# A change to a kernel

A Trainium2 kernel in raw Bass. Each change is traced through the code before it is run; then its result is given, and at the end why.

## The inputs

From the reference program:

~~~python
kernel_name = 'mk_decoder_preln_d1_seqx_r4_f9e012'
~~~

The reference program's inputs, by name, type and shape:

~~~text
x: float32 [1, 2048, 256]
ctx_1024: float32 [1, 1601, 256]
mask_BxSxS2_bf1: bool [1, 2048, 1601]
L0_attn_Wq: float32 [256, 256]
L0_attn_bq: float32 [256]
L0_attn_Wv: float32 [256, 256]
L0_attn_bv: float32 [256]
L0_attn_anomaly_matrix: float32 [256, 256]
L0_xattn_Wq: float32 [256, 256]
L0_xattn_Wkv: float32 [256, 512]
L0_xattn_Wo: float32 [256, 256]
L0_ffn_W1: float32 [4, 256, 1024]
L0_ffn_b1: float32 [4, 1024]
L0_ffn_W2: float32 [4, 1024, 256]
L0_ffn_b2: float32 [4, 256]
L0_ffn_Wg: float32 [256, 4]
L0_ffn_bg: float32 [4]
~~~

## The kernel

This version passes the check below. Parts that the changes do not touch are left out, as marked.

~~~python
from contextlib import ExitStack
import numpy as np
import concourse.bass as bass
from concourse import mybir
ALU = mybir.AluOpType
ACT = mybir.ActivationFunctionType
AX = mybir.AxisListType
F32 = mybir.dt.float32
F32R = mybir.dt.float32r
F16 = mybir.dt.float16
BF16 = mybir.dt.bfloat16
U8 = mybir.dt.uint8
I32 = mybir.dt.int32
U32 = mybir.dt.uint32
P = 128
N = 2048
D = 256
C = D // P
T = N // P
M = 1601
H = 4
HD = D // H
KB = 402
MP = 4 * KB
MC = -(-M // P)
MLAST = M - (MC - 1) * P
NB = N // 512
# ... lines 28 to 30 left out
EPS = 1e-5
# ... lines 32 to 36 left out
REC = D + 4
BLOCKS = T + E - 1
XROWS = SPARE + E * P
V_TOP = 4096.0
RING = 4
NOBODY = 65536.0
LOOP = False
DBG = False
def split_groups(h):
# ... lines 46 to 60 stand in the diff
    return 0 <= j - stage_of(use) < T
def previous_use(use, j):
    k = USES.index(use)
    bank = k % 2
    for back in range(3):
        order = USES[:k] if back == 0 else USES
        for at in range(len(order) - 1, -1, -1):
            if at % 2 == bank and active(USES[at], j - back):
                return USES[at], back
    return None, 0
def build(nc, io):
    with ExitStack() as ctx:
        emit(nc, io, ctx)
def emit(nc, io, ctx):
    def sb(name, shape, dt, on=None):
        return (on or ctx).enter_context(nc.sbuf_tensor(name, shape, dt))
    def sem(name):
        return ctx.enter_context(nc.semaphore(name))
# ... lines 79 to 81 left out
    flip = ctx.enter_context(nc.psum_tensor("flip", [P, 2, 512], F32))
    self_out = ctx.enter_context(nc.psum_tensor("self_out", [P, 512], F32))
    cross_out = ctx.enter_context(nc.psum_tensor("cross_out", [P, 512], F32))
# ... lines 85 to 88 left out
    minus_half = sb("minus_half", [P, T], F32)
# ... lines 90 to 97 left out
    wq_cross = sb("wq_cross", [P, 2, C, D], F32R)
# ... lines 99 to 162 left out
    x_tile = sb("x_tile", [P, D], F32, loop)
# ... lines 164 to 166 left out
    exp_cross = sb("exp_cross", [P, 2, MP], F32, loop)
    ps_self = sb("ps_self", [P, 2, 2, 512], F32R, loop)
    ps_cross = sb("ps_cross", [P, 2, 2, 512], F16, loop)
    x1 = sb("x1", [P, D], F32, loop)
    x1_old = sb("x1_old", [P, D], F32, loop)
    xn = sb("xn", [P, D], F32, loop)
    xt = sb("xt", [P, 2, C, P], F32R, loop)
    qs = sb("qs", [P, H, 2, HD], F32R, loop)
    qt = sb("qt", [P, H, P], F32R, loop)
    o_sum = sb("o_sum", [P, H, HD], F32, loop)
    o_tile = sb("o_tile", [P, D], F32, loop)
    ot = sb("ot", [P, 2, C, P], F32R, loop)
    record = sb("record", [P, REC], F32, loop)
    xn3 = sb("xn3", [P, D], F32, loop)
    x3t = sb("x3t", [P, C, P], F32, loop)
    pads = sb("pads", [P, REC], F32, loop)
    bs1 = sb("bs1", [P, 6], F32, loop)
    mv1 = sb("mv1", [P, 2], F32, loop)
    rs1 = sb("rs1", [P, 2], F32, loop)
    bs3 = sb("bs3", [P, 6], F32, loop)
    mv3 = sb("mv3", [P, 2], F32, loop)
    rs3 = sb("rs3", [P, 2], F32, loop)
    norm_col = sb("norm_col", [P, 1], F32, loop)
    smax = sb("smax", [P, NB], F32, loop)
    sneg = sb("sneg", [P, 1], F32, loop)
    sden = sb("sden", [P, 1], F32, loop)
    scoef = sb("scoef", [P, 2], F32, loop)
    xneg = sb("xneg", [P, 2, 2], F32, loop)
    xden = sb("xden", [P, H], F32, loop)
# ... lines 196 to 245 left out
    x_loaded = sem("x_loaded")
    mask_loaded = sem("mask_loaded")
    scores_ready = sem("scores_ready")
    max_part = sem("max_part")
# ... lines 250 to 254 left out
    s_used = sem("s_used")
    norm_ready = sem("norm_ready")
    coef_step = sem("coef_step")
    x1_ready = sem("x1_ready")
    stats1 = sem("stats1")
    rstd1 = sem("rstd1")
    xn_ready = sem("xn_ready")
    xn_flipped = sem("xn_flipped")
    xt_hi = sem("xt_hi")
    xt_lo = sem("xt_lo")
    q_ready = sem("q_ready")
    qs_hi = sem("qs_hi")
    qs_lo = sem("qs_lo")
    q_flipped = sem("q_flipped")
    qt_ready = sem("qt_ready")
    bias_ready = sem("bias_ready")
    xs_ready = sem("xs_ready")
    xmax_a = sem("xmax_a")
    xmax = sem("xmax")
    xexp = sem("xexp")
# ... lines 275 to 277 left out
    x_used = sem("x_used")
    o_summed = sem("o_summed")
    o_step = sem("o_step")
    o_ready = sem("o_ready")
    o_flipped = sem("o_flipped")
    ot_hi = sem("ot_hi")
    ot_lo = sem("ot_lo")
# ... lines 285 to 290 stand in the diff
    rstd3 = sem("rstd3")
    xn3_ready = sem("xn3_ready")
    x3_flipped = sem("x3_flipped")
    x3t_ready = sem("x3t_ready")
    gate_ready = sem("gate_ready")
    logits_ready = sem("logits_ready")
    gate_step = sem("gate_step")
    onehot_ready = sem("onehot_ready")
    rank_ready = sem("rank_ready")
# ... lines 300 to 302 left out
    dest_ready = sem("dest_ready")
    token_set = sem("token_set")
    token_next = sem("token_next")
    routed = sem("routed")
    s_pads = sem("s_pads")
    s_pad_ok = sem("s_pad_ok")
    s_dbg = sem("s_dbg")
# ... lines 310 to 351 left out
    def bank(use):
        return USES.index(use) % 2
# ... lines 354 to 378 left out
    def _(sp):
# ... lines 380 to 392 left out
        wkv = io["Wkv"].rearrange("(c p) n -> p c n", p=P)
        sp.dma_start(w2_raw[:, 0, :, :], wkv[:, :, 0:D]).then_inc(s_w2, 16)
        sp.dma_start(w2_raw[:, 1, :, :], wkv[:, :, D:2 * D]).then_inc(s_w2, 16)
        sp.dma_start(w2_raw[:, 2, :, :], io["xWq"].rearrange("(c p) n -> p c n", p=P)).then_inc(s_w2, 16)
        sp.dma_start(w2_raw[:, 3, :, :], io["Wo"].rearrange("(c p) n -> p c n", p=P)).then_inc(s_w2, 16)
        ctx_v = io["ctxT"].rearrange("(c p) m -> p c m", p=P)
# ... lines 399 to 404 left out
        def loads_a(t):
            sp.dma_start(u_tile[:, :, :].bitcast(F32), u_dram[bass.ds(t, 1), :, :, :].rearrange("a p c s -> p (a c) s")).then_inc(u_loaded, 16)
        def loads_x(t):
            sp.dma_start(x_tile[:, :], io["x"][bass.ds(t * P, P), :]).then_inc(x_loaded, 16)
        def loads_m(t):
            sp.dma_start(mask_tile[:, :], io["mask"][bass.ds(t * P, P), :]).then_inc(mask_loaded, 16)
        loads_a(0)
# ... lines 412 to 430 stand in the diff
        for n in range(2 * E):
            e = n % E
            if n >= 2:
                sp.wait_ge(w_hi, n - 1)
                sp.wait_ge(w_lo, n - 1)
            if n < E:
                sp.dma_start(w_stage[:, n % 2, :].rearrange("p (c n) -> p c n", c=C),
                             io["W1"][e].rearrange("(c p) n -> p c n", p=P)).then_inc(w_loaded[n % 2], 16)
            else:
                sp.dma_start(w_stage[:, n % 2, :].rearrange("p (c n) -> p c n", c=FC),
                             io["W2"][e].rearrange("(c p) n -> p c n", p=P)).then_inc(w_loaded[n % 2], 16)
            if n == 1:
                sp.dma_start(b1_row[:, :], bass.AP(io["b1"].tensor, 0, [[0, P], [1, E * DF]])).then_inc(b_loaded, 16)
                sp.dma_start(b2_row[:, :], bass.AP(io["b2"].tensor, 0, [[0, P], [1, E * D]])).then_inc(b_loaded, 16)
# ... lines 445 to 463 left out
    def _(pool):
# ... lines 465 to 492 left out
        pool.tensor_tensor(lnw[:, 1, :], lnw[:, 0, :], minus_half[:, :], ALU.pow).then_inc(s_ln, 1)
        pool.tensor_tensor(lnw[:, 2, :], mv_pro[:, :, 1], plus_half[:, :], ALU.pow).then_inc(s_ln, 1)
# ... lines 495 to 498 left out
        pool.partition_all_reduce(v_max[:, 1:2], v_max[:, 0:1], P, bass.bass_isa.ReduceOp.max).then_inc(s_vall, 1)
        pool.wait_ge(s_pro1, 6)
        pool.memset(mask_bias[:, M:MP], PAD_BIAS).then_inc(s_pads, 1)
        pool.memset(pads[:, :], 0.0).then_inc(s_pads, 1)
        pool.wait_ge(s_pads, 2)
        pool.memset(pads[:, D:REC], NOBODY).then_inc(s_pads, 1)
        pool.memset(record[:, D + 1:REC], 0.0).then_inc(s_pads, 1)
        pool.wait_ge(s_pads, 4)
        for n in range(E):
# ... lines 508 to 549 stand in the diff
        for e in range(E):
            pool.wait_ge(pad_dest_i, 1)
            pool.indirect_dma_start(out=rows_dram[:, :], out_offset=bass.IndirectOffsetOnAxis(ap=pad_i[:, e:e + 1], axis=0),
                                    in_=pads[:, :], in_offset=None).then_inc(pads_out, 16)
        def blocks(b, k):
            def norm(b, k):
                pool.wait_ge(f_eps, b + 1)
                pool.tensor_tensor(rs_f[:, 1:2], rs_f[:, 0:1], minus_half[:, 0:1], ALU.pow).then_inc(f_rstd, 1)
# ... lines 558 to 560 left out
                pool.wait_ge(s_pads, 4)
# ... lines 562 to 579 left out
    def _(pe):
        def three(out, lhs, rhs, first=True, last=True):
            n = 0
            for c in range(C):
                for a, b in ((0, 0), (0, 1), (1, 0)):
                    mm = pe.matmul(out, lhs(a, c), rhs(b, c), start=(n == 0 and first), stop=(n == 3 * C - 1 and last))
                    n += 1
            return mm
# ... lines 588 to 639 left out
        def self_scores(j, k, n):
            if n == 0:
                pe.wait_ge(u_loaded, 16 * (j + 1))
            if k >= 2:
                pe.wait_ge(xmax_a if n < 2 else xmax, 4 * (j - 1))
            elif k == 1:
                pe.wait_ge(self_exp, 1)
            three(scores[:, n, :], lambda a, c: u_tile[:, a * C + c, :],
                  lambda b, c: keys_self[:, b, c, n * 512:(n + 1) * 512]).then_inc(scores_ready, 1)
        def self_flip(j, k, g):
            use = ("s", g)
            if g == 0:
                pe.wait_ge(self_exp, j + 1)
            wait_bank(use, j, k)
            for n in range(4):
                m = 4 * g + n
                tr = pe.transpose(flip[:, bank(use), n * P:(n + 1) * P], exp_self[:, m * P:(m + 1) * P], ident[:, :])
            tr.then_inc(s_flipped, 1)
        def self_values(j, k, g):
            pe.wait_ge(s_lo, 4 * j + g + 1)
            if g == 0 and k >= 1:
                pe.wait_ge(x1_ready, j)
            for n in range(4):
                m = 4 * g + n
                for a, b in ((0, 0), (0, 1), (1, 0)):
# ... lines 665 to 683 stand in the diff
            if g == 0:
                pe.wait_ge(xexp, 4 * t + h + 1)
            wait_bank(use, j, k)
            for n, m in enumerate(XG[g]):
                rows = P if m < MC - 1 else MLAST
                tr = pe.transpose(flip[0:rows, bank(use), n * P:(n + 1) * P], exp_cross[:, h % 2, m * P:m * P + rows], ident[:, :])
            tr.then_inc(x_flipped, 1)
        def cross_values(j, k, h, g):
            t = j - stage_of(("x", h, g))
            pe.wait_ge(x_lo, 16 * t + 4 * h + g + 1)
            if h == 0 and g == 0 and k >= 2:
                pe.wait_ge(o_summed, t)
            for n, m in enumerate(XG[g]):
                rows = P if m < MC - 1 else MLAST
                pe.matmul(cross_out[:, h * P:(h + 1) * P], ps_cross[0:rows, g % 2, 0, n * P:(n + 1) * P],
                          vals_cross[0:rows, m, h, :, :], start=(m == 0), stop=False, skip_group_check=True)
                mm = pe.matmul(cross_out[:, h * P:h * P + HD], ps_cross[0:rows, g % 2, 1, n * P:(n + 1) * P],
                               vals_cross[0:rows, m, h, 0, :], start=False, stop=(m == MC - 1), skip_group_check=True)
            mm.then_inc(x_used, 1)
        def small(use, j, k, ready, value, filled, work):
            pe.wait_ge(ready, value)
            wait_bank(use, j, k)
            work(flip[:, bank(use), :]).then_inc(filled, 1)
        def flip_row(src):
            def work(out):
                for c in range(C):
                    tr = pe.transpose(out[:, c * P:(c + 1) * P], src[:, c * P:(c + 1) * P], ident[:, :])
                return tr
            return work
        def flip_queries(out):
            for h in range(H):
                tr = pe.transpose(out[:, h * P:(h + 1) * P], qs[:, h, :, :].bitcast(F32), ident[:, :])
            return tr
        def gate(out):
            for c in range(C):
                mm = pe.matmul(out[:, 0:E], x3t[:, c, :], wg[:, c, :], start=(c == 0), stop=(c == C - 1))
            return mm
        def rank(out):
            pe.matmul(out[:, 0:E], below[:, :], onehot16[:, :], start=True, stop=True)
# ... lines 723 to 782 stand in the diff
        def flip_x(b, k):
            pe.wait_ge(f_xn, b + 1)
            for c in range(C):
                tr = pe.transpose(self_out[:, c * P:(c + 1) * P], xn_f[:, c * P:(c + 1) * P], ident[:, :])
            tr.then_inc(f_x_flipped, 1)
        def blocks(b, k):
            if k == 0:
                flip_x(0, 0)
            if k >= 1:
                for n in range(2):
                    pe.wait_ge(f_gelu, 2 * (b - 1) + n + 1)
                    for c in range(4):
                        f = 4 * n + c
                        tr = pe.transpose(flip[:, n, c * P:(c + 1) * P], hidden[:, f * P:(f + 1) * P], ident[:, :])
                    tr.then_inc(f_h_flipped, 1)
            if k < BLOCKS:
# ... lines 799 to 801 left out
                off = pe.value_load(table[0:1, 1, bass.ds(b, 1)], min_val=0, max_val=(E - 1) * DF)
# ... lines 803 to 807 left out
            if k >= 1:
# ... lines 809 to 813 left out
                for f in range(FC):
                    if f % 4 == 0:
                        pe.wait_ge(f_ht_lo, 2 * (b - 1) + f // 4 + 1)
                    for a, p in ((0, 0), (0, 1), (1, 0)):
                        mm = pe.matmul(cross_out[:, 0:D], ht[:, a, f, :], w2s[:, p, f, bass.ds(off2, D)],
# ... lines 819 to 822 left out
    def _(act):
        def copy(out, in_, **kw):
            return act.activation(out, in_, ACT.Copy, **kw)
# ... lines 826 to 828 left out
        for g in range(GROUPS):
# ... lines 830 to 835 left out
            for o in range(C):
                act.wait_ge(s_q, C * g + o + 1)
                act.activation(keys_self[:, 0, o, g * 512:(g + 1) * 512], scores[:, o, :], ACT.Identity,
                               bias=bq_col[:, o:o + 1]).then_inc(s_qhi, 1)
# ... lines 840 to 842 left out
            for o in range(C):
# ... lines 844 to 847 left out
                act.activation(u_out[:, :, o, :], out[:, :].rearrange("p (t s) -> p t s", t=4), ACT.Copy,
                               scale=1.0 / 16.0).then_inc(s_uhi, 1)
# ... lines 850 to 873 left out
        for m in range(MC):
            act.activation(vals_cross[:, m, :, 0, :], v_f32[:, m, :].rearrange("p (h d) -> p h d", h=H), ACT.Copy,
                           scale=v_scale[:, 0:1]).then_inc(s_vxhi, 1)
        act.wait_ge(s_vxlo, MC)
        act.wait_ge(s_klo, 4 * H)
        copy(barrier[:, 2:3], ident[:, 0:1]).then_inc(s_pro1, 1)
        act.wait_ge(s_pro1, 6)
        def cross_hi(j, k, h, g):
            use = ("x", h, g)
            t = j - stage_of(use)
            act.wait_ge(x_flipped, 16 * t + 4 * h + g + 1)
            if h + g + k > 3 + 0:
                pass
            w = len(XG[g]) * P
            rows = P if g < NG - 1 else MLAST
            if not (k == 1 and h == 0 and g < 2):
                act.wait_ge(x_used, 16 * t + 4 * h + g - 1)
            copy(ps_cross[0:rows, g % 2, 0, 0:w], flip[0:rows, bank(use), 0:w]).then_inc(x_hi, 1)
        def self_hi(j, k, g):
            act.wait_ge(s_flipped, 4 * j + g + 1)
            if not (k == 0 and g < 2):
                act.wait_ge(s_used, 4 * j + g - 1)
            copy(ps_self[:, g % 2, 0, :], flip[:, bank(("s", g)), :]).then_inc(s_hi, 1)
# ... lines 897 to 915 stand in the diff
                act.activation(qt[:, :, :], flip[:, bank(("qs",)), :].rearrange("p (h s) -> p h s", h=H), ACT.Copy,
                               scale=HD ** -0.5).then_inc(qt_ready, 1)
            if a:
                act.wait_ge(self_max, j + 1)
                if k >= 1:
                    act.wait_ge(s_used, 4 * j)
                    act.wait_ge(x1_ready, j)
# ... lines 923 to 950 stand in the diff
        copy(barrier[:, 0:1], ident[:, 0:1]).then_inc(attention_done, 1)
        act.wait_ge(attention_done, 3)
        for n in range(2 * E):
            e = n % E
            act.wait_ge(w_loaded[n % 2], 16 * (n // 2 + 1))
            if n < E:
                copy(w1s[:, 0, :, e * DF:(e + 1) * DF], w_stage[:, n % 2, :].rearrange("p (c n) -> p c n", c=C)).then_inc(w_hi, 1)
            else:
                copy(w2s[:, 0, :, e * D:(e + 1) * D], w_stage[:, n % 2, :].rearrange("p (c n) -> p c n", c=FC)).then_inc(w_hi, 1)
        def blocks(b, k):
            def x_hi_f(b):
                act.wait_ge(f_x_flipped, b + 1)
                copy(xt_f[:, 0, :, :], self_out[:, 0:D].rearrange("p (c s) -> p c s", c=C)).then_inc(f_xt_hi, 1)
# ... lines 964 to 983 left out
    def _(dve):
        def low(out, full, hi):
            return dve.tensor_tensor(out, full, hi, ALU.subtract)
# ... lines 987 to 1080 left out
        def cross_lo(j, k, h, g):
            use = ("x", h, g)
            t = j - stage_of(use)
            w = len(XG[g]) * P
            rows = P if g < NG - 1 else MLAST
            dve.wait_ge(x_hi, 16 * t + 4 * h + g + 1)
            low(ps_cross[0:rows, g % 2, 1, 0:w], flip[0:rows, bank(use), 0:w], ps_cross[0:rows, g % 2, 0, 0:w]).then_inc(x_lo, 1)
        def self_lo(j, k, g):
            dve.wait_ge(s_hi, 4 * j + g + 1)
            low(ps_self[:, g % 2, 1, :], flip[:, bank(("s", g)), :], ps_self[:, g % 2, 0, :].bitcast(F32)).then_inc(s_lo, 1)
        def part_max(j, k, n):
            dve.wait_ge(scores_ready, 4 * j + n + 1)
            dve.tensor_reduce(smax[:, n:n + 1], scores[:, n, :], AX.X, ALU.max).then_inc(max_part, 1)
        def cross_max(j, k, h, half):
            dve.wait_ge(xs_ready, 8 * (j - 1) + 2 * h + half + 1)
            if half == 0:
                if h == 0:
                    dve.wait_ge(bias_ready, j)
                if h >= 2 or k >= 2:
                    dve.wait_ge(x_flipped, 16 * (j - 1) + 4 * (h - 1))
            else:
                dve.wait_ge(xmax_a, 4 * (j - 1) + h + 1)
            cols = slice(2 * half * KB, 2 * (half + 1) * KB)
            dve.tensor_tensor_reduce(exp_cross[:, h % 2, cols].rearrange("p (n s) -> p n s", n=2),
                                     scores[:, 2 * half:2 * half + 2, 0:KB],
                                     mask_bias[:, cols].rearrange("p (n s) -> p n s", n=2), -1.0,
                                     xneg[:, h % 2, 0:1] if half else MAX_CAP, ALU.add, ALU.min,
# ... lines 1108 to 1208 stand in the diff
                g[0] += 1
                op.then_inc(gate_step, 1)
                dve.wait_ge(gate_step, 6 * (j - 2) + g[0])
            dve.wait_ge(gate_ready, j - 1)
            dve.tensor_tensor(logits[:, :], flip[:, bank(("gate",)), 0:E], bg_row[:, :], ALU.add).then_inc(logits_ready, 1)
            dve.wait_ge(logits_ready, j - 1)
            step(dve.tensor_reduce(gsc[:, 0, 0:1], logits[:, :], AX.X, ALU.max))
            step(dve.scalar_tensor_tensor(out=gsc[:, 1, :], in0=logits[:, :], scalar=gsc[:, 0, 0:1], in1=expert_w[:, :],
                                          op0=ALU.is_equal, op1=ALU.mult))
            step(dve.tensor_reduce(gsc[:, 2, 0:1], gsc[:, 1, :], AX.X, ALU.max))
            step(dve.tensor_scalar(gsc[:, 3, 0:1], gsc[:, 2, 0:1], 0.0, float(E), ALU.is_equal, ALU.mult))
            step(dve.tensor_tensor(gsc[:, 4, 0:1], gsc[:, 3, 0:1], gsc[:, 2, 0:1], ALU.add))
            step(dve.tensor_scalar(onehot[:, :], expert_w[:, :], gsc[:, 4, 0:1], None, ALU.is_equal))
            if k > 2:
                dve.wait_ge(rank_ready, j - 2)
            dve.tensor_copy(onehot16[:, :], onehot[:, :]).then_inc(onehot_ready, 1)
        def ranks(j, k):
            dve.wait_ge(rank_ready, j - 1)
            dve.tensor_tensor(rank_e[:, :], flip[:, bank(("rank",)), 0:E], seen[:, :], ALU.add).then_inc(rank_added, 1)
            dve.wait_ge(rank_added, j - 1)
            dve.tensor_tensor(seen[:, :], flip[:, bank(("rank",)), E:2 * E], seen[:, :], ALU.add).then_inc(rank_used, 1)
            dve.tensor_tensor_reduce(gsc[:, 5, :], rank_e[:, :], onehot[:, :], 1.0, 0.0, ALU.mult, ALU.add,
                                     dest[:, 0:1]).then_inc(dest_step, 1)
            dve.wait_ge(dest_step, j - 1)
            if k > 2:
                dve.wait_ge(routed, 16 * (j - 2))
            dve.tensor_copy(dest_i[:, :], dest[:, :]).then_inc(dest_ready, 1)
# ... lines 1236 to 1246 left out
        def step(op):
# ... lines 1248 to 1261 left out
        step(dve.scalar_tensor_tensor(out=tab[:, 2, :], in0=tab[:, 0, :], scalar=float(REGION), in1=block_no[:, 1, :],
                                      op0=ALU.mult, op1=ALU.add))
        step(dve.scalar_tensor_tensor(out=tab[:, 3, :], in0=tab[:, 1, :], scalar=-float(P), in1=tab[:, 2, :],
                                      op0=ALU.mult, op1=ALU.add))
# ... lines 1266 to 1372 left out
    arrays, io = {}, {}
    for name, a in laid_out.items():
        arrays[name] = _np.ascontiguousarray(a)
        io[name] = nc.dram_tensor(name, arrays[name].shape, _mybir.dt.from_np(arrays[name].dtype), kind="ExternalInput").ap()
# ... lines 1377 to 1380 left out
~~~

## The check

Each version is built for the chip and then run in the instruction-level simulator with its race detector on. The run must end, and the outputs must be finite and agree with the reference within bounds. A version can fail by a data race, a semaphore race, a deadlock, NaN or inf, wrong values, a read of memory that it has not written, or a refusal by the build. The simulator fills memory that was never written with NaN and refuses most reads of bytes that still belong to an earlier tile. The race detector takes semaphore waits and drains, with what follows from them, as order. Queue order serves between TensorE's matmuls and transposes, except in the row-tile case below; on another engine it does not order a compute instruction's write after an earlier compute instruction's read, whatever the distance. It also counts as data races, when nothing orders them, two engines on one PSUM bank and 32-partition quadrant, reads included; two matmuls from different row tiles of one tiling mode into one bank and quadrant; and two Pool instructions in which different Q7 cores both read or both write the same 16 partitions, the cores being counted from each operand's start partition. A wait on an engine's compute instruction covers its earlier compute instructions. Most reads of SBUF or PSUM bytes last written under another tensor's name are refused, padding included.

## Change 1, to the kernel above

~~~diff
--- before.py
+++ after.py
@@ -46,15 +46,15 @@
     return [range(g, min(g + 4, MC)) for g in range(0, MC, 4)]
 XG = split_groups(0)
 NG = len(XG)
-USES = ([("x", 3, 0), ("x", 3, 1), ("xn",), ("x", 3, 2), ("x", 3, 3), ("xq",), ("qs",), ("o",), ("wo",)]
-        + [("s", 0), ("x3",), ("s", 1), ("x", 0, 0), ("x", 0, 1), ("x", 0, 2), ("x", 0, 3), ("gate",)]
-        + [("s", 2), ("x", 1, 0), ("x", 1, 1), ("x", 1, 2), ("x", 1, 3), ("rank",)]
-        + [("s", 3), ("x", 2, 0), ("x", 2, 1), ("x", 2, 2), ("x", 2, 3)])
+STEPS = ([("x", 2, 2), ("x", 2, 3)] + [("x", 3, g) for g in range(4)] + [("s", g) for g in range(4)]
+         + [("x", h, g) for h in (0, 1) for g in range(4)] + [("x", 2, 0), ("x", 2, 1)])
+SMALL = {4: ("qs",), 8: ("o",), 10: ("wo",), 13: ("xn",), 14: ("x3",), 15: ("xq",), 16: ("gate",), 19: ("rank",)}
+USES = [use for n, step in enumerate(STEPS) for use in ([step, SMALL[n]] if n in SMALL else [step])]
 assert len(USES) % 2 == 0
 def stage_of(use):
-    if use[0] == "s":
+    if use[0] in ("s", "xn", "xq"):
         return 0
-    if use[0] in ("xn", "xq", "qs") or (use[0] == "x" and use[1] < 3):
+    if use[0] == "qs" or (use[0] == "x" and (use[1] < 2 or use[1:] in ((2, 0), (2, 1)))):
         return 1
     return 2
 def active(use, j):
@@ -285,6 +285,7 @@
     wo_ready = sem("wo_ready")
     x2_ready = sem("x2_ready")
     x1_copied = sem("x1_copied")
+    record_filled = sem("record_filled")
     stats3 = sem("stats3")
     mean1 = sem("mean1")
     mean3 = sem("mean3")
@@ -412,19 +413,14 @@
         loads_x(0)
         loads_m(0)
         def body(j, k):
+            if 1 <= k <= T - 1:
+                sp.wait_ge(bias_ready, j)
+                loads_m(j)
             if k < T - 1:
                 sp.wait_ge(scores_ready, 4 * j + 4)
                 loads_a(j + 1)
-            if 1 <= k <= T - 1:
-                sp.wait_ge(x1_ready, j)
-                loads_x(j)
-            if 1 <= k <= T - 1:
-                sp.wait_ge(bias_ready, j)
-                loads_m(j)
-            if DBG and k >= 2:
-                sp.wait_ge(dest_ready, j - 1)
-                sp.wait_ge(token_set, j - 1)
-                sp.dma_start(io["dbg"][bass.ds((j - 2) * P, P), :], record[:, :]).then_inc(s_dbg, 16)
+                sp.wait_ge(x1_ready, j + 1)
+                loads_x(j + 1)
         run_pipeline(sp, body)
         sp.wait_ge(attention_done, 3)
         sp.wait_ge(routed, 16 * T)
@@ -508,42 +504,43 @@
             pool.dma_start(rows_dram[SPARE + n * P:SPARE + (n + 1) * P, :], pads[:, :]).then_inc(s_pad_ok, 16)
         def body(j, k):
             a, b, c = k < T, 1 <= k <= T, k >= 2
-            if b:
-                pool.wait_ge(stats1, 2 * j)
-                pool.tensor_tensor(rs1[:, 1:2], rs1[:, 0:1], minus_half[:, 0:1], ALU.pow).then_inc(rstd1, 1)
+            if c:
+                if k > 2:
+                    pool.wait_ge(routed, 16 * (j - 2))
+                pool.wait_ge(x1_copied, j - 1)
+                pool.wait_ge(s_pads, 4)
+                pool.tensor_copy(record[:, 0:D], x1_old[:, :]).then_inc(record_filled, 1)
+            if b:
+                if c:
+                    pool.wait_ge(record_filled, j - 1)
+                pool.wait_ge(x1_ready, j)
+                pool.wait_ge(s_pads, 4)
+                pool.tensor_copy(x1_old[:, :], x1[:, :]).then_inc(x1_copied, 1)
                 if c:
                     pool.wait_ge(xmax, 4 * (j - 1))
                 pool.wait_ge(mask_loaded, 16 * j)
-                pool.wait_ge(s_pads, 1)
+                pool.wait_ge(s_pads, 4)
                 pool.tensor_scalar(mask_bias[:, 0:M], mask_tile[:, :], -1.0, MASKED, ALU.add, ALU.mult).then_inc(bias_ready, 1)
             if a:
                 if b:
                     pool.wait_ge(coef_step, 2 * j)
-                pool.wait_ge(s_pads, 1)
+                pool.wait_ge(s_pads, 4)
                 pool.tensor_copy(norm_col[:, :], norms[:, bass.ds(j, 1)]).then_inc(norm_ready, 1)
+                pool.wait_ge(stats1, 2 * j + 2)
+                pool.tensor_tensor(rs1[:, 1:2], rs1[:, 0:1], minus_half[:, 0:1], ALU.pow).then_inc(rstd1, 1)
             if c:
                 pool.wait_ge(stats3, 2 * (j - 1))
                 pool.tensor_tensor(rs3[:, 1:2], rs3[:, 0:1], minus_half[:, 0:1], ALU.pow).then_inc(rstd3, 1)
-            if b:
-                if c:
-                    pool.wait_ge(x2_ready, j - 1)
-                pool.wait_ge(x1_ready, j)
-                pool.wait_ge(s_pads, 1)
-                pool.tensor_copy(x1_old[:, :], x1[:, :]).then_inc(x1_copied, 1)
-            if c:
                 if k > 2:
                     pool.wait_ge(token_next, j - 2)
-                    pool.wait_ge(routed, 16 * (j - 2))
-                pool.wait_ge(s_pads, 1)
+                pool.wait_ge(s_pads, 4)
                 pool.tensor_copy(record[:, D:D + 1], token[:, :]).then_inc(token_set, 1)
                 pool.wait_ge(token_set, j - 1)
-                pool.wait_ge(s_pads, 1)
+                pool.wait_ge(s_pads, 4)
                 pool.tensor_scalar(token[:, :], token[:, :], float(P), 1.0, ALU.add, ALU.mult).then_inc(token_next, 1)
                 pool.wait_ge(x2_ready, j - 1)
                 pool.wait_ge(dest_ready, j - 1)
-                if DBG:
-                    pool.wait_ge(s_dbg, 16 * (j - 1))
-                pool.wait_ge(s_pads, 1)
+                pool.wait_ge(s_pads, 4)
                 pool.indirect_dma_start(out=rows_dram[:, :], out_offset=bass.IndirectOffsetOnAxis(ap=dest_i[:, 0:1], axis=0),
                                         in_=record[:, :], in_offset=None).then_inc(routed, 16)
         run_pipeline(pool, body)
@@ -665,19 +662,18 @@
                     mm = pe.matmul(self_out[:, 0:D], ps_self[:, g % 2, a, n * P:(n + 1) * P], vals_self[:, m, b, :],
                                    start=(m == 0 and a == 0 and b == 0), stop=(m == T - 1 and a == 1))
             mm.then_inc(s_used, 1)
-        def cross_scores(j, k, h):
-            if h == 0:
+        def cross_scores(j, k, h, half):
+            if h == 0 and half == 0:
                 pe.wait_ge(qt_ready, j)
                 if k < T:
                     pe.wait_ge(self_exp, j + 1)
-            for n in range(4):
-                if h > 0 or k >= T:
-                    pe.wait_ge(xmax_a if n < 2 else xmax, 4 * (j - 1) + h)
+            if h > 0 or k >= T:
+                pe.wait_ge(xmax if half else xmax_a, 4 * (j - 1) + h)
+            for n in (2 * half, 2 * half + 1):
                 for part in range(2):
                     mm = pe.matmul(scores[:, n, 0:KB], qt[:, h, :], keys_cross[:, part, h, n * KB:(n + 1) * KB],
                                    start=(part == 0), stop=(part == 1))
-                if n % 2:
-                    mm.then_inc(xs_ready, 1)
+            mm.then_inc(xs_ready, 1)
         def cross_flip(j, k, h, g):
             use = ("x", h, g)
             t = j - stage_of(use)
@@ -723,60 +719,104 @@
             return pe.matmul(out[:, E:2 * E], ones[:, :], onehot16[:, :], start=True, stop=True)
         def body(j, k):
             a, b, c = k < T, 1 <= k <= T, k >= 2
+            if c:
+                cross_flip(j, k, 2, 2)
             if a:
                 self_scores(j, k, 0)
             if c:
+                cross_values(j, k, 2, 1)
+                cross_flip(j, k, 2, 3)
+            if a:
+                self_scores(j, k, 1)
+            if c:
+                cross_values(j, k, 2, 2)
                 cross_flip(j, k, 3, 0)
+            if a:
+                self_scores(j, k, 2)
+            if c:
+                cross_values(j, k, 2, 3)
                 cross_flip(j, k, 3, 1)
             if a:
-                self_scores(j, k, 1)
-            if b:
-                small(("xn",), j, k, xn_ready, j, xn_flipped, flip_row(xn))
+                self_scores(j, k, 3)
             if c:
                 cross_values(j, k, 3, 0)
                 cross_flip(j, k, 3, 2)
+            if b:
+                small(("qs",), j, k, qs_lo, j, q_flipped, flip_queries)
+            if c:
                 cross_values(j, k, 3, 1)
                 cross_flip(j, k, 3, 3)
-            if b:
-                small(("xq",), j, k, xt_lo, j, q_ready,
-                      lambda out: three(out[:, 0:D], lambda a, c: xt[:, a, c, :], lambda b, c: wq_cross[:, b, c, :]))
-            if a:
-                self_scores(j, k, 2)
-            if c:
                 cross_values(j, k, 3, 2)
+            if a:
+                self_flip(j, k, 0)
+            if b:
+                cross_scores(j, k, 0, 0)
+            if c:
                 cross_values(j, k, 3, 3)
-            if b:
-                small(("qs",), j, k, qs_lo, j, q_flipped, flip_queries)
-            if a:
-                self_scores(j, k, 3)
+            if a:
+                self_flip(j, k, 1)
+            if b:
+                cross_scores(j, k, 0, 1)
+            if a:
+                self_values(j, k, 0)
+                self_flip(j, k, 2)
             if c:
                 small(("o",), j, k, o_ready, j - 1, o_flipped, flip_row(o_tile))
+            if b:
+                cross_scores(j, k, 1, 0)
+            if a:
+                self_values(j, k, 1)
+                self_flip(j, k, 3)
+            if b:
+                cross_scores(j, k, 1, 1)
+            if a:
+                self_values(j, k, 2)
+            if b:
+                cross_flip(j, k, 0, 0)
+            if c:
                 small(("wo",), j, k, ot_lo, j - 1, wo_ready,
                       lambda out: three(out[:, 0:D], lambda a, c: ot[:, a, c, :], lambda b, c: wo_cross[:, b, c, :]))
-            for h in range(H):
-                if a:
-                    self_flip(j, k, h)
-                if b:
-                    cross_scores(j, k, h)
-                if h == 0 and c:
-                    small(("x3",), j, k, xn3_ready, j - 1, x3_flipped, flip_row(xn3))
-                if h and b:
-                    cross_flip(j, k, h - 1, 0)
-                if a:
-                    self_values(j, k, h)
-                if h and b:
-                    cross_flip(j, k, h - 1, 1)
-                    cross_values(j, k, h - 1, 0)
-                    cross_flip(j, k, h - 1, 2)
-                    cross_values(j, k, h - 1, 1)
-                    cross_flip(j, k, h - 1, 3)
-                if h == 1 and c:
-                    small(("gate",), j, k, x3t_ready, j - 1, gate_ready, gate)
-                if h == 2 and c:
-                    small(("rank",), j, k, onehot_ready, j - 1, rank_ready, rank)
-                if h and b:
-                    cross_values(j, k, h - 1, 2)
-                    cross_values(j, k, h - 1, 3)
+            if a:
+                self_values(j, k, 3)
+            if b:
+                cross_flip(j, k, 0, 1)
+                cross_values(j, k, 0, 0)
+                cross_flip(j, k, 0, 2)
+                cross_scores(j, k, 2, 0)
+                cross_values(j, k, 0, 1)
+                cross_flip(j, k, 0, 3)
+                cross_scores(j, k, 2, 1)
+            if a:
+                small(("xn",), j, k, xn_ready, j + 1, xn_flipped, flip_row(xn))
+            if b:
+                cross_values(j, k, 0, 2)
+                cross_flip(j, k, 1, 0)
+            if c:
+                small(("x3",), j, k, xn3_ready, j - 1, x3_flipped, flip_row(xn3))
+            if b:
+                cross_values(j, k, 0, 3)
+                cross_flip(j, k, 1, 1)
+            if a:
+                small(("xq",), j, k, xt_lo, j + 1, q_ready,
+                      lambda out: three(out[:, 0:D], lambda a, c: xt[:, a, c, :], lambda b, c: wq_cross[:, b, c, :]))
+            if b:
+                cross_values(j, k, 1, 0)
+                cross_flip(j, k, 1, 2)
+                cross_scores(j, k, 3, 0)
+            if c:
+                small(("gate",), j, k, x3t_ready, j - 1, gate_ready, gate)
+            if b:
+                cross_values(j, k, 1, 1)
+                cross_flip(j, k, 1, 3)
+                cross_scores(j, k, 3, 1)
+                cross_values(j, k, 1, 2)
+                cross_flip(j, k, 2, 0)
+                cross_values(j, k, 1, 3)
+                cross_flip(j, k, 2, 1)
+            if c:
+                small(("rank",), j, k, onehot_ready, j - 1, rank_ready, rank)
+            if b:
+                cross_values(j, k, 2, 0)
         run_pipeline(pe, body)
         pe.wait_ge(x2_ready, T)
         pe.wait_ge(table_ready, 3)
@@ -897,19 +937,12 @@
         def body(j, k):
             a, b, c = k < T, 1 <= k <= T, k >= 2
             if c:
+                cross_hi(j, k, 2, 2)
+                cross_hi(j, k, 2, 3)
                 cross_hi(j, k, 3, 0)
                 cross_hi(j, k, 3, 1)
-            if b:
-                act.wait_ge(xn_flipped, j)
-                copy(xt[:, 0, :, :], flip[:, bank(("xn",)), 0:D].rearrange("p (c s) -> p c s", c=C)).then_inc(xt_hi, 1)
-            if c:
                 cross_hi(j, k, 3, 2)
-                cross_hi(j, k, 3, 3)
-            if b:
-                act.wait_ge(q_ready, j)
-                if k >= 2:
-                    act.wait_ge(q_flipped, j - 1)
-                copy(qs[:, :, 0, :], flip[:, bank(("xq",)), 0:D].rearrange("p (h d) -> p h d", h=H)).then_inc(qs_hi, 1)
+            if b:
                 act.wait_ge(q_flipped, j)
                 if k >= 2:
                     act.wait_ge(xs_ready, 8 * (j - 1))
@@ -923,28 +956,54 @@
                 act.activation(exp_self[:, :].rearrange("p (n s) -> p n s", n=NB), scores[:, :, :], ACT.Exp,
                                bias=sneg[:, 0:1], accum_out=sden[:, 0:1]).then_inc(self_exp, 1)
             if c:
+                cross_hi(j, k, 3, 3)
+            if a:
+                self_hi(j, k, 0)
+                self_hi(j, k, 1)
+                self_hi(j, k, 2)
+            if c:
                 act.wait_ge(o_flipped, j - 1)
                 copy(ot[:, 0, :, :], flip[:, bank(("o",)), 0:D].rearrange("p (c s) -> p c s", c=C)).then_inc(ot_hi, 1)
-            for h in range(H):
-                if a:
-                    self_hi(j, k, h)
-                if h == 0 and c:
-                    act.wait_ge(x3_flipped, j - 1)
-                    if k > 2:
-                        act.wait_ge(gate_ready, j - 2)
-                    copy(x3t[:, :, :], flip[:, bank(("x3",)), 0:D].rearrange("p (c s) -> p c s", c=C)).then_inc(x3t_ready, 1)
-                if h and b:
-                    cross_hi(j, k, h - 1, 0)
-                    cross_hi(j, k, h - 1, 1)
-                    cross_hi(j, k, h - 1, 2)
-                if h and b:
-                    cross_hi(j, k, h - 1, 3)
-                if b:
-                    act.wait_ge(xmax, 4 * (j - 1) + h + 1)
-                    if h == 0 and c:
-                        act.wait_ge(o_step, 2 * (j - 1))
-                    act.activation(exp_cross[:, h % 2, :], exp_cross[:, h % 2, :], ACT.Exp, bias=xneg[:, h % 2, 1:2],
-                                   scale=-1.0, accum_out=xden[:, h:h + 1]).then_inc(xexp, 1)
+            if b:
+                cross_exp(j, k, 0)
+            if a:
+                self_hi(j, k, 3)
+            if b:
+                cross_hi(j, k, 0, 0)
+                cross_exp(j, k, 1)
+                cross_hi(j, k, 0, 1)
+                cross_hi(j, k, 0, 2)
+                cross_hi(j, k, 0, 3)
+            if a:
+                act.wait_ge(xn_flipped, j + 1)
+                copy(xt[:, 0, :, :], flip[:, bank(("xn",)), 0:D].rearrange("p (c s) -> p c s", c=C)).then_inc(xt_hi, 1)
+            if b:
+                cross_hi(j, k, 1, 0)
+            if c:
+                act.wait_ge(x3_flipped, j - 1)
+                if k > 2:
+                    act.wait_ge(gate_ready, j - 2)
+                copy(x3t[:, :, :], flip[:, bank(("x3",)), 0:D].rearrange("p (c s) -> p c s", c=C)).then_inc(x3t_ready, 1)
+            if b:
+                cross_exp(j, k, 2)
+                cross_hi(j, k, 1, 1)
+            if a:
+                act.wait_ge(q_ready, j + 1)
+                if k >= 1:
+                    act.wait_ge(q_flipped, j)
+                copy(qs[:, :, 0, :], flip[:, bank(("xq",)), 0:D].rearrange("p (h d) -> p h d", h=H)).then_inc(qs_hi, 1)
+            if b:
+                cross_hi(j, k, 1, 2)
+                cross_hi(j, k, 1, 3)
+                cross_hi(j, k, 2, 0)
+                cross_hi(j, k, 2, 1)
+                cross_exp(j, k, 3)
+        def cross_exp(j, k, h):
+            act.wait_ge(xmax, 4 * (j - 1) + h + 1)
+            if h == 0 and k >= 2:
+                act.wait_ge(o_step, 2 * (j - 1))
+            act.activation(exp_cross[:, h % 2, :], exp_cross[:, h % 2, :], ACT.Exp, bias=xneg[:, h % 2, 1:2],
+                           scale=-1.0, accum_out=xden[:, h:h + 1]).then_inc(xexp, 1)
         run_pipeline(act, body)
         act.wait_ge(s_used, 4 * T)
         act.wait_ge(x_used, 16 * T)
@@ -1108,101 +1167,130 @@
                                      xneg[:, h % 2, half:half + 1]).then_inc(xmax if half else xmax_a, 1)
         def body(j, k):
             a, b, c = k < T, 1 <= k <= T, k >= 2
-            if b:
-                dve.wait_ge(self_exp, j)
-                dve.reciprocal(scoef[:, 0:1], sden[:, 0:1]).then_inc(coef_step, 1)
-                dve.wait_ge(coef_step, 2 * j - 1)
-                dve.wait_ge(norm_ready, j)
-                dve.tensor_tensor(scoef[:, 1:2], scoef[:, 0:1], norm_col[:, :], ALU.mult).then_inc(coef_step, 1)
-                dve.wait_ge(coef_step, 2 * j)
-                dve.wait_ge(s_used, 4 * j)
-                dve.wait_ge(x_loaded, 16 * j)
-                if k >= 2:
-                    dve.wait_ge(x1_copied, j - 1)
-                dve.scalar_tensor_tensor(out=x1[:, :], in0=self_out[:, 0:D], scalar=scoef[:, 1:2], in1=x_tile[:, :],
-                                         op0=ALU.mult, op1=ALU.add).then_inc(x1_ready, 1)
-                dve.wait_ge(x1_ready, j)
-                dve.bn_stats(bs1[:, :], x1[:, :]).then_inc(stats1, 1)
+            if c:
+                cross_lo(j, k, 2, 2)
+            if a:
+                part_max(j, k, 0)
+            if c:
+                cross_lo(j, k, 2, 3)
+            if a:
+                part_max(j, k, 1)
             if c:
                 cross_lo(j, k, 3, 0)
-            if b:
-                dve.wait_ge(stats1, 2 * j - 1)
-                dve.bn_aggr(mv1[:, :], bs1[:, :]).then_inc(mean1, 1)
-                dve.wait_ge(mean1, j)
-                dve.tensor_scalar(rs1[:, 0:1], mv1[:, 1:2], EPS, None, ALU.add).then_inc(stats1, 1)
-            if a:
-                part_max(j, k, 0)
+            if a:
+                part_max(j, k, 2)
             if c:
                 cross_lo(j, k, 3, 1)
-            if b:
-                dve.wait_ge(rstd1, j)
-                dve.tensor_scalar(xn[:, :], x1[:, :], mv1[:, 0:1], rs1[:, 1:2], ALU.subtract, ALU.mult).then_inc(xn_ready, 1)
-            if a:
-                part_max(j, k, 1)
-            if b:
-                dve.wait_ge(xt_hi, j)
-                low(xt[:, 1, :, :], flip[:, bank(("xn",)), 0:D].rearrange("p (c s) -> p c s", c=C),
-                    xt[:, 0, :, :].bitcast(F32)).then_inc(xt_lo, 1)
+            if a:
+                part_max(j, k, 3)
+                dve.wait_ge(max_part, 4 * j + 4)
+                dve.tensor_reduce(sneg[:, 0:1], smax[:, :], AX.X, ALU.max, negate=True).then_inc(self_max, 1)
             if c:
                 cross_lo(j, k, 3, 2)
                 cross_lo(j, k, 3, 3)
-            if b:
-                dve.wait_ge(qs_hi, j)
-                low(qs[:, :, 1, :], flip[:, bank(("xq",)), 0:D].rearrange("p (h d) -> p h d", h=H),
-                    qs[:, :, 0, :].bitcast(F32)).then_inc(qs_lo, 1)
-            if a:
-                part_max(j, k, 2)
-            if c:
-                dve.wait_ge(x_used, 16 * (j - 1))
-                dve.tensor_reduce(o_sum[:, :, :], cross_out[:, :].rearrange("p (h two d) -> p h d two", h=H, two=2),
-                                  AX.X, ALU.add).then_inc(o_summed, 1)
+            if a:
+                self_lo(j, k, 0)
+            if c:
                 dve.wait_ge(xexp, 4 * (j - 1))
                 dve.reciprocal(xcoef[:, 0, :], xden[:, :]).then_inc(o_step, 1)
                 dve.wait_ge(o_step, 2 * (j - 1) - 1)
                 dve.tensor_scalar(xcoef[:, 1, :], xcoef[:, 0, :], v_scale[:, 1:2], None, ALU.mult).then_inc(o_step, 1)
+                dve.wait_ge(x_used, 16 * (j - 1))
+                dve.tensor_reduce(o_sum[:, :, :], cross_out[:, :].rearrange("p (h two d) -> p h d two", h=H, two=2),
+                                  AX.X, ALU.add).then_inc(o_summed, 1)
                 dve.wait_ge(o_step, 2 * (j - 1))
                 dve.wait_ge(o_summed, j - 1)
                 dve.tensor_tensor(o_tile[:, :].rearrange("p (h d) -> p h d", h=H), o_sum[:, :, :],
                                   xcoef[:, 1, :].unsqueeze(2).broadcast_to([P, H, HD]), ALU.mult).then_inc(o_ready, 1)
             if a:
-                part_max(j, k, 3)
-                dve.wait_ge(max_part, 4 * j + 4)
-                dve.tensor_reduce(sneg[:, 0:1], smax[:, :], AX.X, ALU.max, negate=True).then_inc(self_max, 1)
+                self_lo(j, k, 1)
+            if b:
+                cross_max(j, k, 0, 0)
+            if a:
+                self_lo(j, k, 2)
+            if b:
+                cross_max(j, k, 0, 1)
             if c:
                 dve.wait_ge(ot_hi, j - 1)
                 low(ot[:, 1, :, :], flip[:, bank(("o",)), 0:D].rearrange("p (c s) -> p c s", c=C),
                     ot[:, 0, :, :].bitcast(F32)).then_inc(ot_lo, 1)
+            if b:
+                cross_max(j, k, 1, 0)
+            if a:
+                self_lo(j, k, 3)
+                dve.reciprocal(scoef[:, 0:1], sden[:, 0:1]).then_inc(coef_step, 1)
+                dve.wait_ge(coef_step, 2 * j + 1)
+                dve.wait_ge(norm_ready, j + 1)
+                dve.tensor_tensor(scoef[:, 1:2], scoef[:, 0:1], norm_col[:, :], ALU.mult).then_inc(coef_step, 1)
+            if b:
+                cross_max(j, k, 1, 1)
+                cross_lo(j, k, 0, 0)
+            if c:
                 dve.wait_ge(wo_ready, j - 1)
-                dve.wait_ge(x1_copied, j - 1)
-                if k > 2:
-                    dve.wait_ge(routed, 16 * (j - 2))
-                dve.tensor_tensor(record[:, 0:D], flip[:, bank(("wo",)), 0:D], x1_old[:, :], ALU.add).then_inc(x2_ready, 1)
+                dve.wait_ge(record_filled, j - 1)
+                dve.tensor_tensor(record[:, 0:D], flip[:, bank(("wo",)), 0:D], record[:, 0:D], ALU.add).then_inc(x2_ready, 1)
+            if a:
+                dve.wait_ge(coef_step, 2 * j + 2)
+                dve.wait_ge(s_used, 4 * j + 4)
+                dve.wait_ge(x_loaded, 16 * (j + 1))
+                if k >= 1:
+                    dve.wait_ge(x1_copied, j)
+                dve.scalar_tensor_tensor(out=x1[:, :], in0=self_out[:, 0:D], scalar=scoef[:, 1:2], in1=x_tile[:, :],
+                                         op0=ALU.mult, op1=ALU.add).then_inc(x1_ready, 1)
+                dve.wait_ge(x1_ready, j + 1)
+                dve.bn_stats(bs1[:, :], x1[:, :]).then_inc(stats1, 1)
+            if c:
                 dve.wait_ge(x2_ready, j - 1)
                 dve.bn_stats(bs3[:, :], record[:, 0:D]).then_inc(stats3, 1)
+            if a:
+                dve.wait_ge(stats1, 2 * j + 1)
+                dve.bn_aggr(mv1[:, :], bs1[:, :]).then_inc(mean1, 1)
+            if b:
+                cross_lo(j, k, 0, 1)
+            if a:
+                dve.wait_ge(mean1, j + 1)
+                dve.tensor_scalar(rs1[:, 0:1], mv1[:, 1:2], EPS, None, ALU.add).then_inc(stats1, 1)
+            if c:
                 dve.wait_ge(stats3, 2 * (j - 1) - 1)
                 dve.bn_aggr(mv3[:, :], bs3[:, :]).then_inc(mean3, 1)
                 dve.wait_ge(mean3, j - 1)
                 dve.tensor_scalar(rs3[:, 0:1], mv3[:, 1:2], EPS, None, ALU.add).then_inc(stats3, 1)
-            for h in range(H):
-                if a:
-                    self_lo(j, k, h)
-                if b:
-                    cross_max(j, k, h, 0)
-                if h == 0 and c:
-                    dve.wait_ge(rstd3, j - 1)
-                    dve.tensor_scalar(xn3[:, :], record[:, 0:D], mv3[:, 0:1], rs3[:, 1:2], ALU.subtract,
-                                      ALU.mult).then_inc(xn3_ready, 1)
-                if b:
-                    cross_max(j, k, h, 1)
-                if h and b:
-                    cross_lo(j, k, h - 1, 0)
-                    cross_lo(j, k, h - 1, 1)
-                    cross_lo(j, k, h - 1, 2)
-                    cross_lo(j, k, h - 1, 3)
-                if h == 1 and c:
-                    gates(j, k)
-                if h == 2 and c:
-                    ranks(j, k)
+            if b:
+                cross_lo(j, k, 0, 2)
+            if a:
+                dve.wait_ge(rstd1, j + 1)
+                dve.tensor_scalar(xn[:, :], x1[:, :], mv1[:, 0:1], rs1[:, 1:2], ALU.subtract, ALU.mult).then_inc(xn_ready, 1)
+            if c:
+                dve.wait_ge(rstd3, j - 1)
+                dve.tensor_scalar(xn3[:, :], record[:, 0:D], mv3[:, 0:1], rs3[:, 1:2], ALU.subtract,
+                                  ALU.mult).then_inc(xn3_ready, 1)
+            if b:
+                cross_lo(j, k, 0, 3)
+                cross_max(j, k, 2, 0)
+            if a:
+                dve.wait_ge(xt_hi, j + 1)
+                low(xt[:, 1, :, :], flip[:, bank(("xn",)), 0:D].rearrange("p (c s) -> p c s", c=C),
+                    xt[:, 0, :, :].bitcast(F32)).then_inc(xt_lo, 1)
+            if b:
+                cross_max(j, k, 2, 1)
+                cross_lo(j, k, 1, 0)
+                cross_lo(j, k, 1, 1)
+            if a:
+                dve.wait_ge(qs_hi, j + 1)
+                low(qs[:, :, 1, :], flip[:, bank(("xq",)), 0:D].rearrange("p (h d) -> p h d", h=H),
+                    qs[:, :, 0, :].bitcast(F32)).then_inc(qs_lo, 1)
+            if b:
+                cross_lo(j, k, 1, 2)
+            if c:
+                gates(j, k)
+            if b:
+                cross_lo(j, k, 1, 3)
+                cross_max(j, k, 3, 0)
+                cross_lo(j, k, 2, 0)
+                cross_max(j, k, 3, 1)
+                cross_lo(j, k, 2, 1)
+            if c:
+                ranks(j, k)
         def gates(j, k):
             g = [0]
             def step(op):
~~~

### Trace

1. The diff, hunk by hunk.
 - USES is rebuilt from STEPS and SMALL. `stage_of` puts xn and xq at stage 0, and puts qs, x heads 0 and 1, and (2,0), (2,1) at stage 1. All other uses are stage 2, including (2,2), (2,3) and head 3.
 - New semaphore `record_filled`.
 - SP: loads_m moves first, then loads_a(j+1), then loads_x(j+1) behind x1_ready j+1. The DBG part goes.
 - Pool: new copy x1_old -> record[:, 0:D], then x1 -> x1_old. The rs1 pow moves under `a`. The s_pads waits become 4.
 - PE: cross_scores is split by half, and body is reordered. `flip` banks follow USES.
 - ACT: body is reordered, with `cross_exp` as a helper.
 - DVE: body is reordered. x1, its stats and xn move to stage 0. record becomes flip + record.

2. Bank order. The indices are (2,2)0 (2,3)1 (3,0)2 (3,1)3 (3,2)4 qs5 (3,3)6 s0 7 s1 8 s2 9 o10 s3 11 (0,0)12 wo13 (0,1)14 (0,2)15 (0,3)16 xn17 (1,0)18 x3 19 (1,1)20 xq21 (1,2)22 gate23 (1,3)24 (2,0)25 (2,1)26 rank27. That is 28 uses, so `assert len(USES) % 2 == 0` holds. The flips and small uses in PE's body come in exactly this order. The body of `wait_bank` is left out.

3. SP loads. Trip 0 waits scores_ready 4, issues loads_a(1), waits x1_ready 1 and issues loads_x(1). Trip 1 waits bias_ready 1, which Pool gives in trip 1 after x1_ready 1 and mask_loaded 16. In trip 15 the mask is loaded a last time, for 256 in all, which matches Pool's wait `16 * j` at j=16. x_loaded reaches 16(j+1) for DVE in trip j. No cycle appears here.

4. Is `record` safe in its new role? Pool in trip j waits routed 16(j-2) for k>2, then x1_copied j-1, and copies. The older record reads by DVE (bn_stats, xn3) precede DVE's dest_ready increment, on which the earlier scatter waited. DVE waits `record_filled, j - 1` before the add. x1_old is overwritten only after `pool.wait_ge(record_filled, j - 1)`. The bytes D+1:REC come from the memset under s_pads 4. In trip 2, x1_old holds tile 0, copied in trip 1. Data and order agree.

5. Removed wait: `dve.wait_ge(self_exp, j)` stood before the reciprocal of sden. The reciprocal now follows self_lo(j,k,3), whose `dve.wait_ge(s_hi, 4 * j + g + 1)` gives 4j+4. ACT raises that after its self Exp, so the wait covers the Exp and its accumulator.

6. x1, xn and rs1 across trips. DVE writes x1 in trip j after x1_copied j. The xn read of x1 in trip j-1 is closed by `dve.wait_ge(xt_hi, j + 1)` in that trip, because xt_hi follows xn_flipped, which follows xn_ready. qs is rewritten after q_flipped j, and qt after xs_ready 8(j-1).

7. Scores banks. cross_scores(h, half) waits xmax_a or xmax at 4(j-1)+h, the previous head's reduction over the same two banks. Head 0 is held by self_exp j+1, or at k>=T by the xmax waits. xs_ready still rises 8 per trip.

8. exp_cross slot 0. cross_max(j,k,0,0) waits x_flipped 16(j-1)-4 = 16(j-2)+12, which includes (2,3) of tile j-2, flipped at the head of trip j. This covers the split of head 2 over two trips.

9. Does the split hold for the value matmuls too? `cross_values` is untouched: `t = j - stage_of(("x", h, g))`, then `pe.wait_ge(x_lo, 16 * t + 4 * h + g + 1)`. PE's body calls it as follows.
 - (2,0) is called under `b` at the trip's end. Its stage is 1, so t=j-1, which is right.
 - (2,1) is called under `c` near the start, after `self_scores(j, k, 0)`. It belongs to tile j-2, the tile that (2,0) served in the trip before.
 - `stage_of(("x", 2, 1))` is 1, because `use[1:] in ((2, 0), (2, 1))`. So t=j-1, one tile too new.
 - (2,2), (2,3) and head 3 have stage 2 and t=j-2, which is right.

10. Trip k=2, with j=2. PE waits x_lo >= 16·1+8+1+1 = 26 in cross_values(2,1). The count for tile 0 would be 10.
 - What x_lo holds: trip 1 ran cross_lo for heads 0 and 1 and for (2,0), (2,1), giving 10.
 - Trip 2 so far: PE has issued cross_flip(2,2), so x_flipped is 11. ACT's cross_hi(2,2) needs x_used 16·0+8+2-1 = 9, which (2,0) of trip 1 supplies. x_hi becomes 11 and DVE's cross_lo(2,2) makes x_lo 11.
 - Next, cross_flip(2,3) stands behind the blocked wait on PE. ACT's cross_hi(2,3) needs x_flipped 12 and x_used 10, and the tenth x_used is the very cross_values that waits.

11. Can anything else raise x_lo to 26? Its printed increment is in cross_lo, one per x use. Number 26 belongs to (2,1) of tile 1, whose flip PE issues almost at the end of trip 2, after the blocked instruction on the same queue. ACT stops at x_flipped 12, and DVE stops at x_hi 12 after at most part_max 0. SP stops at scores_ready 12 or earlier. Nothing can move.

12. Could trips 0 and 1 avoid it? Trip 0 has only `a`. Trip 1 has `a` and `b`, and the call is under `if c`. In trip 1 the flips (0,0)..(2,1), the evacuations and values through (2,0) line up: ACT's cross_hi(2,1) needs x_used 16·0+8+1-1 = 8, given by (1,3), which PE issues before cross_flip(2,1). So the run reaches trip 2 and then stops.

13. Weighing. New operands are ordinary: a Pool SBUF copy, and a DVE add with one PSUM input. No refusal or race was found in the printed lines of the first two trips. The certain fault is the wait of 26 on x_lo, which only later instructions of the waiting engine can lead to. The forecast is a deadlock in trip k=2 on every schedule.

Verdict before the run: it deadlocks (chance of passing: 3 in 100).

### Result

The version deadlocked.

~~~text
DeadlockException: Deadlock detected!
simulate(): machine quiescent with 55 timeline(s) still parked — deadlock:
  core 0 I-102: parked on SemWait { wait: SyncWait { sync_type: semaphore, id: 151, ant_name: Some("scores_ready"), wait_mode: sem_ge_imm, wait_value: Some(12), wait_reg: None }, receive_overhead_ns: 0 }
  core 0 I-12124: parked on SemWait { wait: SyncWait { sync_type: semaphore, id: 178, ant_name: Some("x_flipped"), wait_mode: sem_ge_imm, wait_value: Some(12), wait_reg: None }, receive_overhead_ns: 4 }
  core 0 I-14114: parked on SemWait { wait: SyncWait { sync_type: semaphore, id: 179, ant_name: Some("x_hi"), wait_mode: sem_ge_imm, wait_value: Some(12), wait_reg: None }, receive_overhead_ns: 7 }
[cut]
~~~

## Trying a fix

Steps 9 to 11 found this fault. The message's ACT wait on x_flipped 12, DVE wait on x_hi 12 and SP wait on scores_ready 12 match them; PE's parked line is likely in the cut part. Only (2,1)'s value call needs tile j-2; its flip keeps stage 1.

~~~diff
--- before.py
+++ after.py
@@ -686,5 +686,5 @@
             tr.then_inc(x_flipped, 1)
         def cross_values(j, k, h, g):
-            t = j - stage_of(("x", h, g))
+            t = j - (2 if (h, g) == (2, 1) else stage_of(("x", h, g)))
             pe.wait_ge(x_lo, 16 * t + 4 * h + g + 1)
             if h == 0 and g == 0 and k >= 2:
~~~

In trip 2 the wait becomes x_lo 10, which trip 1 supplies; the tenth x_used then frees cross_hi(2,3). Slot 1 of ps_cross stays guarded by that same count, and stage_of still places the flip for the banks. The printed queues appear to drain through the last trip. The patch adds no instruction or storage. The risk is a fault in left-out lines, such as wait_bank, that the deadlock hid. Chance of passing: 86 in 100.

The patched version passed the check.

The pass confirms that the wrong tile index caused the deadlock, and no hidden second fault shows in this check; the patched version was not run on a chip. The patch cures the fault: the wait now counts the probabilities that (2, 1) reads. It adds no order beyond that and keeps the new schedule. The literal `(2, 1)` must follow if `STEPS` is rotated differently. The forecast's risk rested on left-out lines, `wait_bank` among them.

## Why change 1 failed

The deciding rule comes from the code: a wait that only later work of its own queue can lead to never ends. Before the change, the old body made every value call in the trip of its flip, so one `stage_of` gave the right tile for both. A chip would hang too; the Trainium skill's page on debugging hangs lists unsatisfiable semaphore waits as a cause.

The trace in hindsight. Steps 9 and 10 decided it, and both hold on recounting. So do the 28 uses of step 2 and the head-2 count of step 8. The message bears out the stops named in step 11. One sentence of step 1 is false: "All other uses are stage 2" leaves out the `s` uses, which `stage_of` puts at stage 0 before and after the change; the forecast does not rest on it. The patched version differs only in the tile index, so its pass shows that the checker finds no fault at the places that steps 3 to 8 examined. `wait_bank` and `run_pipeline` are left out; the trace said so for the first and took j = k = 2 without saying so for the second.

To carry over. When a software pipeline is rotated so that a producer and its consumer fall in different trips, recompute the tile index of each call from the trip in which that call stands. Here one `stage_of` served the flip, the evacuations and the value matmul of (2, 1), and the value matmul alone left that stage.
